# A change to a kernel

A Trainium2 kernel in Tile for eight cores. Each change is traced through the code before it is run; then its result is given, and at the end why.

## The inputs

The reference program's inputs, by name, type and shape, before any split over the cores:

~~~text
x: bfloat16 [16, 256, 28, 28]
L0_conv_centroids1: bfloat16 [256, 16, 9]
L0_conv_wsub1: bfloat16 [256, 9, 256]
L0_conv_bn1_gamma: bfloat16 [256]
L0_conv_bn1_beta: bfloat16 [256]
L0_conv_bn1_mean: bfloat16 [256]
L0_conv_bn1_var: bfloat16 [256]
L0_conv_centroids2: bfloat16 [256, 16, 9]
L0_conv_wsub2: bfloat16 [256, 9, 256]
L0_conv_bn2_gamma: bfloat16 [256]
L0_conv_bn2_beta: bfloat16 [256]
L0_conv_bn2_mean: bfloat16 [256]
L0_conv_bn2_var: bfloat16 [256]
L0_conv_se_w1: bfloat16 [256, 16]
L0_conv_se_b1: bfloat16 [16]
L0_conv_se_w2: bfloat16 [16, 256]
L0_conv_se_b2: bfloat16 [256]
~~~

## The kernel

This version passes the check below.

~~~python
import numpy as np
import ml_dtypes
import concourse.bass as bass
import concourse.tile as tile
from concourse import mybir
from concourse.kernels.custom_comms.mesh import tile_mesh_allgather_device
BF = mybir.dt.bfloat16
F32 = mybir.dt.float32
ALU = mybir.AluOpType
ACTF = mybir.ActivationFunctionType
AX = mybir.AxisListType
ET = mybir.EngineType
PSUM = bass.MemoryType.PSUM
DRAM = bass.MemoryType.DRAM
PADN = 904
UNITS = [(0, 16), (16, 12)]
def input_shard_spec():
    return {"x": (("core_a", "core_b", "hbm"), None, None, None)}
def _consts():
    p = np.arange(128)
    c = {}
    c["ident"] = np.eye(128)
    tmpl = np.zeros((128, 128))
    for g in range(4):
        for u in range(2):
            own = (p // 32 == g) & ((p // 16) % 2 == u)
            tmpl[own, 32 * g + 16 * u + 11] = -1.0
    c["tmpl"] = tmpl
    sel = np.zeros((128, 4, 32))
    for q in range(4):
        for pp in range(128):
            sel[pp, q, 8 * q + pp // 16] = 1.0
    c["sel"] = sel.reshape(128, 128)
    bf = np.concatenate([c["ident"], c["tmpl"], c["sel"]], axis=1).astype(ml_dtypes.bfloat16)
    f = np.zeros((128, 144), np.float32)
    f[:, 0:128] = (p[:, None] // 8 == p[None, :] // 8) / 8.0
    for j in range(8):
        f[:, 128 + j] = 2.0 * (p // 16 == j)
    f[:, 140] = np.where(p % 16 == 11, 0.0, 1.0)
    return bf, f
def kernel(tc, ins, outs):
    nc = tc.nc
    bfc_np, fc_np = _consts()
    bfc_d = nc.inline_tensor(bfc_np, name="bfc")
    fc_d = nc.inline_tensor(fc_np, name="fc")
    ones_d = nc.inline_tensor(np.ones((8, 16 * 480), ml_dtypes.bfloat16), name="onesrow")
    x = ins["x"]
    out = outs[0]
    I = lambda k: ins["L0_conv_" + k]
    from contextlib import ExitStack
    with ExitStack() as st:
        st.enter_context(nc.allow_low_precision(reason="bf16 tiles"))
        st.enter_context(nc.allow_non_contiguous_dma(reason="small parameter vectors"))
        cp = st.enter_context(tc.tile_pool(name="cp", bufs=1))
        wk = st.enter_context(tc.tile_pool(name="wk", bufs=2))
        dr = st.enter_context(tc.tile_pool(name="dr", bufs=1, space=DRAM))
        ps = st.enter_context(tc.tile_pool(name="ps", bufs=1, space=PSUM))
        nc.scalar.preload_act_table_set("natural_log_exp_and_others")
        bfc = cp.tile([128, 384], BF, name="bfc_s")
        fc = cp.tile([128, 144], F32, name="fc_s")
        nc.sync.dma_start(out=bfc[:], in_=bfc_d[:, :])
        nc.sync.dma_start(out=fc[:], in_=fc_d[:, :])
        ident = bfc[:, 0:128]
        tmpl = bfc[:, 128:256]
        xs = cp.tile([128, 2, 2, 784], BF, name="xs")
        for im in range(2):
            nc.sync.dma_start(out=xs[:, im], in_=x[im].rearrange("(h p) a b -> p h (a b)", p=128))
        par = cp.tile([128, 10, 2], BF, name="par")
        names = ["bn1_gamma", "bn1_beta", "bn1_mean", "bn1_var", "bn2_gamma", "bn2_beta", "bn2_mean", "bn2_var", "se_b2"]
        for j, nm in enumerate(names):
            nc.gpsimd.dma_start(out=par[:, j, :], in_=I(nm).rearrange("(h p) -> p h", p=128))
        w1 = cp.tile([128, 2, 16], BF, name="w1")
        nc.gpsimd.dma_start(out=w1[:], in_=I("se_w1").rearrange("(h p) r -> p h r", p=128))
        w2 = cp.tile([16, 256], BF, name="w2")
        nc.gpsimd.dma_start(out=w2[:], in_=I("se_w2")[:, :])
        b1 = cp.tile([16, 1], BF, name="b1")
        nc.gpsimd.dma_start(out=b1[:], in_=I("se_b1").rearrange("(p o) -> p o", o=1))
        NP = 4
        Pt = [cp.tile([128, 16, 480], BF, name=f"P{i}") for i in range(NP)]
        for i in range(NP):
            nc.gpsimd.memset(Pt[i][:].bitcast(F32), 0.0)
            for j in range(2):
                nc.gpsimd.dma_start(out=Pt[i][9 + j::16].rearrange("p t n -> p (t n)"), in_=ones_d[0:8, :])
        pad = cp.tile([128, 2, 2, PADN], BF, name="pad")
        nc.vector.memset(pad[:].bitcast(F32), 0.0)
        mT = [cp.tile([128, 480], BF, name=f"mT{i}") for i in range(2)]
        for i in range(2):
            nc.gpsimd.memset(mT[i][:], 0.0)
        pad_d = [dr.tile([2, 256, PADN], BF, name=f"pad_d{i}") for i in range(2)]
        stats = cp.tile([128, 4, 2, 6], F32, name="stats")
        mv = cp.tile([128, 4, 2], F32, name="mv")
        xf = xs[:].rearrange("p i h n -> p (i h) n")
        for j in range(4):
            for k in range(2):
                nc.vector.bn_stats(stats[:, j, k, :], xf[:, j, k * 392:(k + 1) * 392])
            nc.vector.bn_aggr(mv[:, j, :], stats[:, j, :, :])
        sq = cp.tile([128, 4], F32, name="sq")
        nc.vector.tensor_tensor(sq[:], mv[:, :, 0], mv[:, :, 0], op=ALU.mult)
        nc.vector.tensor_tensor(mv[:, :, 1], mv[:, :, 1], sq[:], op=ALU.add)
        gps = ps.tile([128, 4, 2], F32, name="gps", tag="acc0")
        nc.tensor.matmul(gps[:].rearrange("p a b -> p (a b)"), fc[:, 0:128], mv[:].rearrange("p a b -> p (a b)"), start=True, stop=True)
        gmv = cp.tile([128, 4, 2], F32, name="gmv")
        nc.vector.tensor_copy(gmv[:], gps[:])
        grs = cp.tile([128, 4], F32, name="grs")
        gnb = cp.tile([128, 4], F32, name="gnb")
        nc.vector.tensor_tensor(sq[:], gmv[:, :, 0], gmv[:, :, 0], op=ALU.mult)
        nc.vector.tensor_tensor(grs[:], gmv[:, :, 1], sq[:], op=ALU.subtract)
        nc.vector.tensor_scalar(grs[:], grs[:], 0.0, 1e-5, op0=ALU.max, op1=ALU.add)
        nc.scalar.activation(grs[:], grs[:], ACTF.Ln)
        nc.scalar.activation(grs[:], grs[:], ACTF.Exp, scale=-0.5)
        nc.vector.scalar_tensor_tensor(gnb[:], gmv[:, :, 0], -1.0, grs[:], op0=ALU.mult, op1=ALU.mult)
        def pad_in(dst, im, h):
            return pad[:, im, h, 0:900].rearrange("p (r c) -> p r c", c=30)[:, 1:29, 1:29]
        for im in range(2):
            for h in range(2):
                j = im * 2 + h
                nc.vector.tensor_scalar(pad_in(pad, im, h), xs[:, im, h].rearrange("p (r c) -> p r c", c=28),
                                        grs[:, j:j + 1], gnb[:, j:j + 1], op0=ALU.mult, op1=ALU.add)
            nc.sync.dma_start(out=pad_d[0][im].rearrange("(h p) n -> p h n", p=128), in_=pad[:, im])
        inv = cp.tile([128, 2, 2], F32, name="inv")
        shf = cp.tile([128, 2, 2], F32, name="shf")
        for cv in range(2):
            nc.vector.tensor_scalar(inv[:, cv, :], par[:, 4 * cv + 3, :], 1e-5, None, op0=ALU.add)
            nc.scalar.activation(inv[:, cv, :], inv[:, cv, :], ACTF.Ln)
            nc.scalar.activation(inv[:, cv, :], inv[:, cv, :], ACTF.Exp, scale=-0.5)
            nc.vector.tensor_tensor(inv[:, cv, :], inv[:, cv, :], par[:, 4 * cv, :], op=ALU.mult)
            nc.vector.tensor_tensor(shf[:, cv, :], inv[:, cv, :], par[:, 4 * cv + 2, :], op=ALU.mult)
            nc.vector.tensor_tensor(shf[:, cv, :], par[:, 4 * cv + 1, :], shf[:, cv, :], op=ALU.subtract)
        AT = [cp.tile([128, 32, 32], BF, name=f"AT{i}") for i in range(2)]
        BT = [None, None]
        lut = [cp.tile([128, 32, 256], BF, name=f"lut{i}") for i in range(2)]
        def prep(cv):
            BT[cv] = wk.tile([128, 32, 128], BF, name="BT", tag="BT", bufs=1)
            cn = wk.tile([128, 32, 9], BF, name="cn", tag="cn")
            nc.sync.dma_start(out=cn[:], in_=I(f"centroids{cv + 1}").rearrange("(t c) k s -> (c k) t s", c=8))
            T = wk.tile([128, 32, 128], BF, name="T", tag="e", bufs=3)
            nc.vector.tensor_copy(T[:], tmpl.unsqueeze(1).to_broadcast([128, 32, 128]))
            for j in range(8):
                nc.vector.tensor_scalar(T[:, :, 16 * j:16 * j + 9], cn[:], fc[:, 128 + j:129 + j], None, op0=ALU.mult)
            c2 = wk.tile([128, 32, 9], F32, name="c2", tag="c2", bufs=1)
            nc.vector.tensor_tensor(c2[:], cn[:], cn[:], op=ALU.mult)
            nsq = wk.tile([128, 32], F32, name="nsq", tag="nsq")
            nc.vector.tensor_reduce(nsq[:], c2[:], axis=AX.X, op=ALU.add)
            hi = wk.tile([128, 32], BF, name="hi", tag="hi")
            lo = wk.tile([128, 32], F32, name="lo", tag="lo")
            nc.vector.tensor_scalar(hi[:], nsq[:], -1.0, None, op0=ALU.mult)
            nc.vector.scalar_tensor_tensor(lo[:], nsq[:], -1.0, hi[:], op0=ALU.mult, op1=ALU.subtract)
            for j in range(8):
                nc.vector.tensor_scalar(T[:, :, 16 * j + 9], hi[:], fc[:, 128 + j:129 + j], 0.5, op0=ALU.mult, op1=ALU.mult)
                nc.vector.tensor_scalar(T[:, :, 16 * j + 10], lo[:], fc[:, 128 + j:129 + j], 0.5, op0=ALU.mult, op1=ALU.mult)
            for b in range(4):
                tp = ps.tile([128, 8, 128], BF, name="tp", tag="bz")
                for k in range(8):
                    nc.tensor.transpose(tp[:, k, :], T[:, 8 * b + k, :], ident)
                nc.vector.tensor_scalar(BT[cv][:, 8 * b:8 * b + 8, :], tp[:], fc[:, 140:141], None, op0=ALU.mult)
                for g in range(4):
                    nc.scalar.copy(AT[cv][32 * g:32 * g + 32, 8 * b:8 * b + 8, :], tp[32 * g:32 * g + 32, :, 32 * g:32 * g + 32])
            for hh in range(2):
                wP = wk.tile([128, 16, 256], BF, name="wP", tag="e", bufs=3)
                nc.gpsimd.memset(wP[:].bitcast(F32), 0.0)
                wv = I(f"wsub{cv + 1}").rearrange("(t j) s o -> s j t o", j=8)
                for s in range(9):
                    nc.sync.dma_start(out=wP[s::16], in_=wv[s][:, 16 * hh:16 * hh + 16, :])
                for q in range(4):
                    lg = [ps.tile([128, 2, 512], F32, name=f"lg{k}", tag=f"lg{k}") for k in range(2)]
                    for i in range(4):
                        for g in range(4):
                            tl = 4 * q + i
                            nc.tensor.matmul(lg[g // 2][32 * i:32 * i + 32, g % 2, 0:256], AT[cv][32 * g:32 * g + 32, 16 * hh + tl, :],
                                             wP[32 * g:32 * g + 32, tl, :], start=True, stop=True, tile_position=(32 * g, 32 * i))
                    for k in range(2):
                        for g2 in range(2):
                            g = 2 * k + g2
                            dst = lut[cv][:, 16 * hh + 4 * g + q, :]
                            if g2 == 0:
                                nc.vector.tensor_scalar(dst, lg[k][:, g2, 0:256], 0.5, None, op0=ALU.mult)
                            else:
                                nc.scalar.mul(dst, lg[k][:, g2, 0:256], 0.5)
        prep(0)
        ybn = cp.tile([128, 2, 2, 784], BF, name="ybn")
        ysum = cp.tile([128, 2, 2, 2], F32, name="ysum")
        H = [(cv, im, U, h) for cv in range(2) for im in range(2) for U in range(2) for h in range(2)]
        NH = len(H)
        state = {}
        def load_patches(n):
            cv, im, U, h = H[n]
            r0, nr = UNITS[U]
            P = Pt[n % NP]
            pv = pad_d[cv][im].rearrange("(t j) n -> j t n", j=8)
            for s in range(9):
                off = (r0 + s // 3) * 30 + s % 3
                nc.sync.dma_start(out=P[s::16, :, 0:nr * 30], in_=pv[:, 16 * h:16 * h + 16, off:off + nr * 30])
        def stage_B(n):
            cv, im, U, h = H[n]
            r0, nr = UNITS[U]
            P = Pt[n % NP]
            mt = mT[n % 2]
            pieces = []
            for pt in range(nr // 4):
                m = wk.tile([128, 8, 16], BF, name="m", tag="m")
                def piece(tb, pt=pt, m=m):
                    B = ps.tile([128, 512], F32, name="B", tag="bz")
                    for k in range(4):
                        tl = 4 * tb + k
                        nc.tensor.matmul(B[0:120, 128 * k:128 * k + 128],
                                         P[:, tl, 120 * pt:120 * pt + 120],
                                         BT[cv][:, 16 * h + tl, :], start=True, stop=True)
                    nc.vector.tensor_reduce(m[0:120, :, 4 * tb:4 * tb + 4].rearrange("p j t -> p t j"),
                                            B[0:120].rearrange("p (t j k) -> p t j k", t=4, j=8), axis=AX.X, op=ALU.max)
                def fin(pt=pt, m=m):
                    mp = ps.tile([128, 120], BF, name="mp", tag="bz")
                    nc.tensor.transpose(mp[:], m[0:120].rearrange("p j t -> p (j t)"), ident[0:120, 0:120])
                    nc.scalar.copy(mt[:, 120 * pt:120 * pt + 120], mp[:])
                for tb in range(4):
                    pieces.append(lambda tb=tb, f=piece: f(tb))
                pieces.append(fin)
            def send():
                md_ = dr.tile([8, 16, 480], BF, name=f"md{n}")
                nc.gpsimd.dma_start(out=md_[:].rearrange("j t n -> (j t) n"), in_=mt[:])
                nc.gpsimd.dma_start(out=P[11::16].rearrange("p t n -> p (t n)"), in_=md_[:].rearrange("j t n -> j (t n)"))
            pieces.append(send)
            return pieces
        def stage_A(n, q):
            cv, im, U, h = H[n]
            r0, nr = UNITS[U]
            N = nr * 28
            P = Pt[n % NP]
            if q == 0:
                state[n] = dict(e=wk.tile([128, 16, 448], BF, name="e", tag="e", bufs=3))
            e = state[n]["e"]
            lg = [ps.tile([128, 2, 512], F32, name=f"lg{k}", tag=f"lg{k}") for k in range(2)]
            for i in range(4):
                for g in range(4):
                    tl = 4 * q + i
                    nc.tensor.matmul(lg[g // 2][32 * i:32 * i + 32, g % 2, 0:N], AT[cv][32 * g:32 * g + 32, 16 * h + tl, :],
                                     P[32 * g:32 * g + 32, tl, 0:nr * 30].rearrange("p (r c) -> p r c", c=30)[:, :, 0:28],
                                     start=True, stop=True, tile_position=(32 * g, 32 * i))
            ev = e[:].rearrange("p (g q) n -> p g q n", q=4)
            for k in range(2):
                nc.scalar.activation(ev[:, 2 * k:2 * k + 2, q, 0:N], lg[k][:, :, 0:N], ACTF.Exp)
        def stage_Z(n):
            cv, im, U, h = H[n]
            N = UNITS[U][1] * 28
            e = state[n]["e"]
            Z = ps.tile([128, 512], F32, name="Z", tag="Z")
            for q in range(4):
                for g in range(4):
                    nc.tensor.matmul(Z[32 * g:32 * g + 32, 0:N], bfc[:, 256 + 32 * q:288 + 32 * q], e[:, 4 * g + q, 0:N],
                                     start=(q == 0), stop=(q == 3), tile_position=(0, 32 * g))
            lz = wk.tile([128, 448], F32, name="lz", tag="lz")
            R = wk.tile([128, 448], BF, name="R", tag="R")
            nc.scalar.activation(lz[:, 0:N], Z[:, 0:N], ACTF.Ln)
            nc.scalar.activation(R[:, 0:N], lz[:, 0:N], ACTF.Exp, scale=-1.0)
            Rd = dr.tile([8, 16, N], BF, name=f"Rd{n}")
            nc.sync.dma_start(out=Rd[:].rearrange("i j n -> j i n"), in_=R[:, 0:N])
            for k in range(2):
                Rf = wk.tile([128, 8 * 448], BF, name="Rb", tag="Rb", bufs=3)
                Rb = Rf[:, 0:8 * N].rearrange("p (j n) -> p j n", n=N)
                nc.sync.dma_start(out=Rf[:, 0:8 * N], in_=Rd[:, 8 * k:8 * k + 8, :].rearrange("i j n -> i (j n)").unsqueeze(1).to_broadcast([8, 16, 8 * N]))
                for jj in range(0, 8, 4):
                    j0 = 8 * k + jj
                    nc.vector.tensor_tensor(e[:, j0:j0 + 4, 0:N], e[:, j0:j0 + 4, 0:N], Rb[:, jj:jj + 4, :], op=ALU.mult)
        acc = [None, None]
        def stage_main(n, g):
            cv, im, U, h = H[n]
            r0, nr = UNITS[U]
            N = nr * 28
            e = state[n]["e"]
            if h == 0 and g == 0:
                for o in range(2):
                    acc[o] = ps.tile([128, 512], F32, name=f"acc{o}", tag=f"acc{o}")
            for q in range(4):
                for o in range(2):
                    nc.tensor.matmul(acc[o][:, 0:N], lut[cv][:, 16 * h + 4 * g + q, 128 * o:128 * o + 128], e[:, 4 * g + q, 0:N],
                                     start=(h == 0 and g == 0 and q == 0), stop=(h == 1 and g == 3 and q == 3))
            if h == 1 and g == 3:
                for o in range(2):
                    if cv == 0:
                        dst = pad[:, im, o, 0:900].rearrange("p (r c) -> p r c", c=30)[:, 1 + r0:1 + r0 + nr, 1:29]
                        nc.scalar.activation(dst, acc[o][:, 0:N].rearrange("p (r c) -> p r c", c=28), ACTF.Relu,
                                             bias=shf[:, 0, o:o + 1], scale=inv[:, 0, o:o + 1])
                    else:
                        nc.scalar.activation(ybn[:, im, o, r0 * 28:r0 * 28 + N], acc[o][:, 0:N], ACTF.Identity,
                                             bias=shf[:, 1, o:o + 1], scale=inv[:, 1, o:o + 1],
                                             accum_out=ysum[:, im, o, U:U + 1])
                if cv == 0 and U == 1:
                    nc.sync.dma_start(out=pad_d[1][im].rearrange("(h p) n -> p h n", p=128), in_=pad[:, im])
        load_patches(0)
        load_patches(1)
        with tc.manual_schedule(engines={ET.PE}):
            for n in range(NH + 2):
                if n == 6:
                    prep(1)
                if n + 2 < NH:
                    load_patches(n + 2)
                bp = stage_B(n + 2) if n + 2 < NH and H[n + 2][0] == 1 else []
                nb = len(bp)
                for q in range(4):
                    if n < NH:
                        stage_A(n, q)
                    lo, hi = nb * q // 4, nb * (q + 1) // 4
                    mid = (lo + hi) // 2
                    for f in bp[lo:mid]:
                        f()
                    if n >= 2:
                        stage_main(n - 2, q)
                    for f in bp[mid:hi]:
                        f()
                if n < NH:
                    stage_Z(n)
        ym = cp.tile([128, 2, 2], F32, name="ym")
        nc.vector.tensor_reduce(ym[:], ysum[:], axis=AX.X, op=ALU.add)
        ymb = cp.tile([128, 2, 2], BF, name="ymb")
        nc.vector.tensor_scalar(ymb[:], ym[:], 1.0 / 784.0, None, op0=ALU.mult)
        s1 = ps.tile([16, 2], F32, name="s1", tag="Z")
        for o in range(2):
            nc.tensor.matmul(s1[:], w1[:, o, :], ymb[:, :, o], start=(o == 0), stop=(o == 1))
        r1 = cp.tile([16, 2], BF, name="r1")
        b1f = cp.tile([16, 1], F32, name="b1f")
        nc.vector.tensor_copy(b1f[:], b1[:])
        nc.vector.tensor_scalar(r1[:], s1[:], b1f[:, 0:1], 0.0, op0=ALU.add, op1=ALU.max)
        s2 = ps.tile([128, 2, 2], F32, name="s2", tag="bz")
        for o in range(2):
            nc.tensor.matmul(s2[:, o, :], w2[:, 128 * o:128 * o + 128], r1[:], start=True, stop=True)
        hb = cp.tile([128, 2], F32, name="hb")
        nc.vector.tensor_scalar(hb[:], par[:, 8, :], 0.5, None, op0=ALU.mult)
        sg = cp.tile([128, 2, 2], F32, name="sg")
        for o in range(2):
            nc.scalar.activation(sg[:, o, :], s2[:, o, :], ACTF.Tanh, bias=hb[:, o:o + 1], scale=0.5)
        nc.vector.tensor_scalar(sg[:], sg[:], 0.5, 0.5, op0=ALU.mult, op1=ALU.add)
        mine = cp.tile([128, 2, 2, 784], BF, name="mine")
        for im in range(2):
            for o in range(2):
                j = im * 2 + o
                gx = wk.tile([128, 784], F32, name="gx", tag="e", bufs=3)
                nc.vector.tensor_scalar(gx[:], xs[:, im, o], grs[:, j:j + 1], gnb[:, j:j + 1], op0=ALU.mult, op1=ALU.add)
                nc.vector.scalar_tensor_tensor(gx[:], ybn[:, im, o], sg[:, o, im:im + 1], gx[:], op0=ALU.mult, op1=ALU.add)
                nc.vector.scalar_tensor_tensor(mine[:, im, o], gx[:], 0.0, xs[:, im, o], op0=ALU.max, op1=ALU.add)
        md = dr.tile([128, 3136], BF, name="md")
        ed = dr.tile([8, 128, 3136], BF, name="ed")
        nc.sync.dma_start(out=md[:], in_=mine[:].rearrange("p i h n -> p (i h n)"))
        tile_mesh_allgather_device(tc, ed[:], md[:], replica_groups=[list(range(8))])
        ov = out.rearrange("(r i) (h p) a b -> r p (i h) (a b)", i=2, h=2)
        for r in range(8):
            nc.sync.dma_start(out=ov[r], in_=ed[r].rearrange("p (j n) -> p j n", n=784))
~~~

## The check

Each version is built for the chip and then run in the instruction-level simulator with its race detector on. The run must end, and the outputs must be finite and agree with the reference within bounds. A version can fail by a data race, a semaphore race, a deadlock, NaN or inf, wrong values, a read of memory that it has not written, or a refusal by the build. The simulator fills memory that was never written with NaN and refuses most reads of bytes that still belong to an earlier tile. Tile gives a tile its slot at its first write; tiles of one tag take their slots in the order in which the code first writes them, while other ready work may be reordered; a deadlock over slots is found when the kernel is built. The race detector takes semaphore waits and drains, with what follows from them, as order. Queue order serves between TensorE's matmuls and transposes, except in the row-tile case below; on another engine it does not order a compute instruction's write after an earlier compute instruction's read, whatever the distance. It also counts as data races, when nothing orders them, two engines on one PSUM bank and 32-partition quadrant, reads included; two matmuls from different row tiles of one tiling mode into one bank and quadrant; and two Pool instructions in which different Q7 cores both read or both write the same 16 partitions, the cores being counted from each operand's start partition. A wait on an engine's compute instruction covers its earlier compute instructions. Most reads of SBUF or PSUM bytes last written under another tensor's name are refused, padding included.

## Change 1, to the kernel above

~~~diff
--- before.py
+++ after.py
@@ -149,7 +149,7 @@
                 nc.vector.tensor_scalar(T[:, :, 16 * j + 9], hi[:], fc[:, 128 + j:129 + j], 0.5, op0=ALU.mult, op1=ALU.mult)
                 nc.vector.tensor_scalar(T[:, :, 16 * j + 10], lo[:], fc[:, 128 + j:129 + j], 0.5, op0=ALU.mult, op1=ALU.mult)
             for b in range(4):
-                tp = ps.tile([128, 8, 128], BF, name="tp", tag="bz")
+                tp = ps.tile([128, 8, 128], BF, name="tp", tag="bz", bufs=2)
                 for k in range(8):
                     nc.tensor.transpose(tp[:, k, :], T[:, 8 * b + k, :], ident)
                 nc.vector.tensor_scalar(BT[cv][:, 8 * b:8 * b + 8, :], tp[:], fc[:, 140:141], None, op0=ALU.mult)
@@ -199,7 +199,7 @@
             for pt in range(nr // 4):
                 m = wk.tile([128, 8, 16], BF, name="m", tag="m")
                 def piece(tb, pt=pt, m=m):
-                    B = ps.tile([128, 512], F32, name="B", tag="bz")
+                    B = ps.tile([128, 512], F32, name="B", tag="bz", bufs=2)
                     for k in range(4):
                         tl = 4 * tb + k
                         nc.tensor.matmul(B[0:120, 128 * k:128 * k + 128],
@@ -208,7 +208,7 @@
                     nc.vector.tensor_reduce(m[0:120, :, 4 * tb:4 * tb + 4].rearrange("p j t -> p t j"),
                                             B[0:120].rearrange("p (t j k) -> p t j k", t=4, j=8), axis=AX.X, op=ALU.max)
                 def fin(pt=pt, m=m):
-                    mp = ps.tile([128, 120], BF, name="mp", tag="bz")
+                    mp = ps.tile([128, 120], BF, name="mp", tag="bz", bufs=2)
                     nc.tensor.transpose(mp[:], m[0:120].rearrange("p j t -> p (j t)"), ident[0:120, 0:120])
                     nc.scalar.copy(mt[:, 120 * pt:120 * pt + 120], mp[:])
                 for tb in range(4):
@@ -242,7 +242,7 @@
             cv, im, U, h = H[n]
             N = UNITS[U][1] * 28
             e = state[n]["e"]
-            Z = ps.tile([128, 512], F32, name="Z", tag="Z")
+            Z = ps.tile([128, 512], F32, name="Z", tag="bz", bufs=2)
             for q in range(4):
                 for g in range(4):
                     nc.tensor.matmul(Z[32 * g:32 * g + 32, 0:N], bfc[:, 256 + 32 * q:288 + 32 * q], e[:, 4 * g + q, 0:N],
@@ -261,19 +261,18 @@
                     j0 = 8 * k + jj
                     nc.vector.tensor_tensor(e[:, j0:j0 + 4, 0:N], e[:, j0:j0 + 4, 0:N], Rb[:, jj:jj + 4, :], op=ALU.mult)
         acc = [None, None]
-        def stage_main(n, g):
+        def stage_main(n, g, q):
             cv, im, U, h = H[n]
             r0, nr = UNITS[U]
             N = nr * 28
             e = state[n]["e"]
-            if h == 0 and g == 0:
+            if h == 0 and g == 0 and q == 0:
                 for o in range(2):
                     acc[o] = ps.tile([128, 512], F32, name=f"acc{o}", tag=f"acc{o}")
-            for q in range(4):
-                for o in range(2):
-                    nc.tensor.matmul(acc[o][:, 0:N], lut[cv][:, 16 * h + 4 * g + q, 128 * o:128 * o + 128], e[:, 4 * g + q, 0:N],
-                                     start=(h == 0 and g == 0 and q == 0), stop=(h == 1 and g == 3 and q == 3))
-            if h == 1 and g == 3:
+            for o in range(2):
+                nc.tensor.matmul(acc[o][:, 0:N], lut[cv][:, 16 * h + 4 * g + q, 128 * o:128 * o + 128], e[:, 4 * g + q, 0:N],
+                                 start=(h == 0 and g == 0 and q == 0), stop=(h == 1 and g == 3 and q == 3))
+            if h == 1 and g == 3 and q == 3:
                 for o in range(2):
                     if cv == 0:
                         dst = pad[:, im, o, 0:900].rearrange("p (r c) -> p r c", c=30)[:, 1 + r0:1 + r0 + nr, 1:29]
@@ -285,41 +284,46 @@
                                              accum_out=ysum[:, im, o, U:U + 1])
                 if cv == 0 and U == 1:
                     nc.sync.dma_start(out=pad_d[1][im].rearrange("(h p) n -> p h n", p=128), in_=pad[:, im])
-        load_patches(0)
-        load_patches(1)
+        def load_step(k):
+            cv, im, U, h = H[k]
+            return max(k - 4, 5 + 4 * im if cv else -1)
+        for n in range(4):
+            load_patches(n)
         with tc.manual_schedule(engines={ET.PE}):
             for n in range(NH + 2):
                 if n == 6:
                     prep(1)
-                if n + 2 < NH:
-                    load_patches(n + 2)
                 bp = stage_B(n + 2) if n + 2 < NH and H[n + 2][0] == 1 else []
                 nb = len(bp)
+                done = 0
                 for q in range(4):
                     if n < NH:
                         stage_A(n, q)
-                    lo, hi = nb * q // 4, nb * (q + 1) // 4
-                    mid = (lo + hi) // 2
-                    for f in bp[lo:mid]:
-                        f()
-                    if n >= 2:
-                        stage_main(n - 2, q)
-                    for f in bp[mid:hi]:
-                        f()
+                    for k in range(4):
+                        if n >= 2:
+                            stage_main(n - 2, q, k)
+                        pos = 4 * q + k + 1
+                        upto = nb * pos // 16 if n + 2 not in (8, 12) else nb * max(0, pos - 6) // 10
+                        for f in bp[done:upto]:
+                            f()
+                        done = upto
                 if n < NH:
                     stage_Z(n)
+                for k in range(4, NH):
+                    if load_step(k) == n:
+                        load_patches(k)
         ym = cp.tile([128, 2, 2], F32, name="ym")
         nc.vector.tensor_reduce(ym[:], ysum[:], axis=AX.X, op=ALU.add)
         ymb = cp.tile([128, 2, 2], BF, name="ymb")
         nc.vector.tensor_scalar(ymb[:], ym[:], 1.0 / 784.0, None, op0=ALU.mult)
-        s1 = ps.tile([16, 2], F32, name="s1", tag="Z")
+        s1 = ps.tile([16, 2], F32, name="s1", tag="bz", bufs=2)
         for o in range(2):
             nc.tensor.matmul(s1[:], w1[:, o, :], ymb[:, :, o], start=(o == 0), stop=(o == 1))
         r1 = cp.tile([16, 2], BF, name="r1")
         b1f = cp.tile([16, 1], F32, name="b1f")
         nc.vector.tensor_copy(b1f[:], b1[:])
         nc.vector.tensor_scalar(r1[:], s1[:], b1f[:, 0:1], 0.0, op0=ALU.add, op1=ALU.max)
-        s2 = ps.tile([128, 2, 2], F32, name="s2", tag="bz")
+        s2 = ps.tile([128, 2, 2], F32, name="s2", tag="bz", bufs=2)
         for o in range(2):
             nc.tensor.matmul(s2[:, o, :], w2[:, 128 * o:128 * o + 128], r1[:], start=True, stop=True)
         hb = cp.tile([128, 2], F32, name="hb")
~~~

### Trace

1. Hunks in order.
 - `tp`, `B` and `mp` each gain `bufs=2` on PSUM tag `bz`.
 - `Z` moves from tag `Z` to `bz`, `bufs=2`.
 - `stage_main(n, g, q)` now does one q of a g per call; the `acc0`/`acc1` allocation and the evacuation are gated on q.
 - The first loads become `load_patches(0..3)`; a new `load_step(k)` sets the step at whose end `load_patches(k)` runs. This touches `Pt[k % 4]` and `pad_d`.
 - B pieces are dealt out over 16 positions, with a delayed formula for n+2 in (8, 12).
 - `s1` moves to `bz`; `s2` gains `bufs=2`.

2. PSUM space. Before: acc0 1, acc1 1, bz 1, Z 1, and lg0 and lg1 with `[128, 2, 512]` F32 = 4 KiB = 2 banks each, so 8 banks. After: acc0 1, acc1 1, bz 2, lg0 2, lg1 2, again 8. The largest bz tile is `tp`, 8 × 128 × 2 = 2048 bytes, one bank. All six users of `bz` (tp, B, mp, Z, s1, s2) say `bufs=2`, and no line still uses tag `Z`. The Trainium skill's PSUM page gives 8 banks of 2 KiB, so the total is exact and fits.

3. Does a bz tile read bytes left by its predecessor?
 - Z: four column slices, `Z[32 * g:32 * g + 32, 0:N]`, all written; Ln reads `Z[:, 0:N]`.
 - B: 4 × 128 columns on rows 0:120; the reduce reads `B[0:120]`.
 - mp: the transpose writes [128, 120] and the copy reads the same. The count of 120 is even and step 1, so the paired 2-byte writes land in place.
 - s1 and s2 are written in full.
 No read goes outside its writes.

4. Accumulation flags in the shared bz banks. Z opens a group per quadrant with `start=(q == 0)`. The PSUM page says a first matmul clears the bank only over the quadrants written, so g=1's start leaves quadrant 0 alone. B, tp or mp never share a live bank with Z, since two live tiles hold different slots. Row tiles: Z uses row position 0 with K=128; B and the transposes begin at row 0 as well. The 32-row tiles that begin at a row other than 0 appear only in lg, whose banks are separate per g (`lg[g // 2][..., g % 2]`). No bank sees two row tiles.

5. `stage_main`. For each n ≥ 2 the loops call g = 0..3 and k = 0..3, the old (g, q) order. For n-2 even (h=0), acc is allocated at g=0, q=0, and only that matmul has start. For n-2 odd, stop and evacuation occur at g=3, q=3. The `start` expression is evaluated per o, and acc0 and acc1 are different banks. B pieces now fall between acc matmuls, but in bz banks, so their starts do not clear acc bits. The next acc tile is first written after the activation reads in code; the release gates it. The old code evacuated after all 32 matmuls of (h=1), as does the new.

6. Is every patch loaded exactly once and before use? H index is 8cv + 4im + 2U + h. `load_step`: k=4..7 give 0,1,2,3; k=8..11 give max(k-4, 5) = 5,5,6,7; k=12..15 give max(k-4, 9) = 9,9,10,11. All lie in 0..17, each once. `stage_A(k)` runs at step k. `stage_B(k)` for k ≥ 8 runs at step k-2: 6..13 against loads at 5,5,6,7,9,9,10,11. Each load ends an earlier step than its B: for k=9, 5 < 7; k=11, 7 < 9; k=12, 9 < 10; k=15, 11 < 13.

7. Does a load clobber a P buffer still to be read? `Pt[k % 4]` was last used by k-4, whose A is at step k-4. Loads run after the stage calls of step `load_step(k)` ≥ k-4: k=9 loads at end of step 5, after A(5) in that step; k=13 at end of step 9, after A(9). The reads precede in trace order, so Tile records the write-after-read and emits the wait.

8. Does a cv=1 load precede the write of `pad_d[1]`, which would leave it reading unwritten DRAM? The write is under `if cv == 0 and U == 1` inside the h=1, g=3, q=3 branch. For im=0 that is main(3), called at step 5; loads 8 and 9 come at the end of step 5, after it. For im=1 it is main(7) at step 9; loads 12 and 13 follow at the end of step 9. This is the tightest bound of the change, and it holds with zero steps to spare. Columns reach at most 18·30 + 2 + 360 = 902 of 904 for U=1, and 62 + 480 = 542 for U=0.

9. Row 11 of P. `send` for n writes `P[11::16]` at step n-2; loads write `s::16` for s in 0..8 only, so they leave it alone. At n=12, P[0] still has row 11 from n=8 when B(12) reads it. BT is multiplied by `fc[:, 140:141]`, 0 where p % 16 == 11, so the finite stale row contributes nothing. For cv=0 row 11 is zero from the memset. Send(12) at step 10 follows A(8) at step 8, tracked.

10. Are all pieces issued? nb is 21 (U=0) or 16 (U=1). The normal formula at pos=16 gives nb; at pos=8 with nb=21 it gives 10. The delayed formula at pos ≤ 6 gives 0, at pos=7 gives 21·1//10 = 2, and at pos=16 gives 21. Both rise monotonically, so `bp[done:upto]` covers each piece once, fin after its four reduces and send last. With empty bp, nb=0. For n=14, `n + 2 < NH` is false and H[16] is never touched. `n + 2 not in (8, 12)` selects steps 6 and 10, as meant.

11. Deadlock over bz: PE is in code order under `manual_schedule`, and bz tiles are first written in that order. A B waits until one of the two slots is free. The reader that frees a slot is a reduce (needs an m slot, freed by the fin transpose of pt-2, earlier on PE), the mp copy (needs mt, freed by send of n-2), or Ln of Z (needs lz, freed by its Exp). Z(5) precedes the tp tiles of prep(1), whose readers write BT and AT[1]. Every wait points to earlier code. Could the fin behind tb=3 stall PE for ever? It waits only for reduces of B tiles already issued.

12. Tag `e`, 3 slots, at step 6: e(4) and e(5) live, T takes the third, then wP, wP, e(6) in turn. Each is released by PE work of prep(1) ahead of A(6). In a general step, e(n-3) ended with main(n-3) in step n-1, so e(n) has a slot. The finer interleave leaves A(n, q) ahead of main(n-2, q, ·), so this order is as before.

13. DMA queue order: loads 8 and 9 on sync wait for the pad_d[1][0] copy, issued earlier on that queue, whose own wait is on main(3)'s activations. Those need the e(3) multiply, fed by Rd(3) loads of step 3, earlier still. Completion is taken by tracked semaphores, which the DMA page requires for a DMA reading what another wrote. No cycle closes. Name reuse: the loop variable k in `load_step` and the piece loop is captured by no closure.

14. Weighing. Banks total exactly 8, all tiles are read only where written, loads are complete and ordered, and the pieces are complete. The riskiest new access is load 8/9 reading `pad_d[1][0]` and load 12/13 reading `pad_d[1][1]` at the end of the very step that writes them; the placement of `load_patches(k)` after the stage calls, with the `5 + 4 * im` floor, closes it. The forecast is a pass, with a slot deadlock in the shared bz tag as the residual risk.

Verdict before the run: it passes the check (chance of passing: 90 in 100).

### Result

The version passed the check.

## Why change 1 passed

A near version produced NaN or inf:

~~~text
concourse.bass_interp.WorkerFailure: Worker process crashed during simulation: 1 (exit code 1), 2 (exit code 1), 3 (exit code 1), 4 (exit code 1), 5 (exit code 1), 6 (exit code 1), 7 (exit code 1), 8 (exit code 1)
Worker 1 raised bass_rust.NonfiniteError: pad_d1_152 has 61440 nan elements, 100%
(The other workers' errors are in this exception's `raised`, and on stderr.)
~~~

From that version to this one:

~~~diff
--- before.py
+++ after.py
@@ -285,5 +285,8 @@
                 if cv == 0 and U == 1:
                     nc.sync.dma_start(out=pad_d[1][im].rearrange("(h p) n -> p h n", p=128), in_=pad[:, im])
-        for n in range(3):
+        def load_step(k):
+            cv, im, U, h = H[k]
+            return max(k - 4, 5 + 4 * im if cv else -1)
+        for n in range(4):
             load_patches(n)
         with tc.manual_schedule(engines={ET.PE}):
@@ -291,6 +294,4 @@
                 if n == 6:
                     prep(1)
-                if n + 3 < NH:
-                    load_patches(n + 3)
                 bp = stage_B(n + 2) if n + 2 < NH and H[n + 2][0] == 1 else []
                 nb = len(bp)
@@ -302,5 +303,6 @@
                         if n >= 2:
                             stage_main(n - 2, q, k)
-                        upto = nb * (4 * q + k + 1) // 16
+                        pos = 4 * q + k + 1
+                        upto = nb * pos // 16 if n + 2 not in (8, 12) else nb * max(0, pos - 6) // 10
                         for f in bp[done:upto]:
                             f()
@@ -308,4 +310,7 @@
                 if n < NH:
                     stage_Z(n)
+                for k in range(4, NH):
+                    if load_step(k) == n:
+                        load_patches(k)
         ym = cp.tile([128, 2, 2], F32, name="ym")
         nc.vector.tensor_reduce(ym[:], ysum[:], axis=AX.X, op=ALU.add)
~~~

The easiest place to break was the point where patches of the second convolution are read from `pad_d[1]`. The store into it sits in `stage_main` under `if cv == 0 and U == 1`, reached for im=0 by main(3) in step 5 and for im=1 by main(7) in step 9. `return max(k - 4, 5 + 4 * im if cv else -1)` puts loads 8 and 9 in step 5 and loads 12 and 13 in step 9. The loop that calls `load_patches(k)` stands after the stage calls, so each store is traced first and Tile makes the load wait for it.

The near version called `load_patches(n + 3)` at the top of the step. At n=5 that is load 8, traced before main(3) of the same step, so no earlier write existed to wait for. Its message names `pad_d1_152` with 61440 NaN elements, 100%. One of load 8's nine DMAs reads 8 · 16 · 480 = 61440 elements, all never written. The message does not name the load. Load 12, traced at n=9 before main(7), has the same size and the same fault, but it refills `Pt[0]` and so waits for load 8; load 8 therefore fails first.

The deciding rules are Tile's, by which dependencies follow traced order, and the check's, by which unwritten memory is NaN. The kernel before the change used `load_patches(n + 2)`, which reaches load 8 in step 6, after the store.

On a chip. No chip run of this version is shown, and a pass in the simulator leaves that open.

The trace in hindsight. The forecast was right. Step 8 decided it: it asked whether a load could come before the write of `pad_d[1]` and closed on steps 5 and 9 with "zero steps to spare"; the near version breaks at that place. Recounting gives loads 4 to 15 at steps 0, 1, 2, 3, 5, 5, 6, 7, 9, 9, 10, 11, eight PSUM banks, 21 or 16 pieces, and columns up to 902 of 904. The pass settles the slot-deadlock doubt over tag `bz` left in step 14.

To carry over. When loads are prefetched earlier in a Tile kernel, check for each load that the store filling its DRAM source is traced before it, including the order inside a single loop step.
